# A change to a kernel

A Trainium2 kernel in raw Bass. Each change is traced through the code before it is run; then its result is given, and at the end why.

## The inputs

From the reference program:

~~~python
kernel_name = 'mk_adaln_d4_jaxref_r8_15a42c'
~~~

The reference program's inputs, by name, type and shape:

~~~text
L0_attn_x: float32 [16, 256, 256]
L0_attn_log_decay: float32 [16]
L0_attn_Wq: float32 [256, 256]
L0_attn_Wk: float32 [256, 256]
L0_attn_Wv: float32 [256, 256]
L0_attn_Wo: float32 [256, 256]
L0_attn_Wg1: float32 [256, 16]
L0_attn_Wg2: float32 [16, 256]
L0_attn_norm_w: float32 [256]
L0_ffn_lut: float32 [16]
L0_ffn_gate_idx: int32 [688, 256]
L0_ffn_up_idx: int32 [688, 256]
L0_ffn_down_idx: int32 [256, 688]
L0_c: float32 [16, 256]
L0_wmod: float32 [256, 1536]
L1_attn_Wq: float32 [256, 256]
L1_attn_Wk: float32 [256, 256]
L1_attn_Wv: float32 [256, 256]
L1_attn_Wo: float32 [256, 256]
L1_attn_lq1: float32 [8]
L1_attn_lk1: float32 [8]
L1_attn_lq2: float32 [8]
L1_attn_lk2: float32 [8]
L1_ffn_gate_w: float32 [8, 256]
L1_ffn_expert_w: float32 [8, 256, 256]
L1_ffn_expert_b: float32 [8, 256]
L1_c: float32 [16, 256]
L1_wmod: float32 [256, 1536]
L2_attn_B: float32 [128, 256]
L2_attn_C: float32 [256, 128]
L2_attn_D: float32 [256]
L2_ffn_weight: float32 [256, 256]
L2_ffn_lora_A: float32 [8, 16, 256]
L2_ffn_lora_B: float32 [8, 256, 16]
L2_ffn_router_w: float32 [8, 256]
L2_c: float32 [16, 256]
L2_wmod: float32 [256, 1536]
L3_attn_w_qkv: float32 [256, 768]
L3_attn_w_out: float32 [256, 256]
L3_attn_decay_param: float32 [16]
L3_ffn_select_weight: float32 [8, 256, 8]
L3_ffn_select_mean_diff: float32 [8, 256]
L3_ffn_imp_center: float32 [8]
L3_ffn_imp_slope: float32 [8]
L3_ffn_lora_update: float32 [8, 256, 8]
L3_ffn_lora_degen: float32 [8, 256, 8]
L3_ffn_bias_w: float32 [8, 256]
L3_ffn_debias_w: float32 [8, 256]
L3_c: float32 [16, 256]
L3_wmod: float32 [256, 1536]
~~~

## The kernel

This version passes the check below. Parts that the changes do not touch are left out, as marked.

~~~python
import math
from contextlib import ExitStack
import numpy as np
import concourse.bass as bass
from concourse import mybir
F32 = mybir.dt.float32
F32R = mybir.dt.float32r
BF16 = mybir.dt.bfloat16
I32 = mybir.dt.int32
ALU = mybir.AluOpType
ACT = mybir.ActivationFunctionType
AX = mybir.AxisListType
P = 128
B = 16
T = 256
TT = T // P
D = 256
KH = D // P
LAYERS = 4
SECTIONS = 6
LN_EPS = 1e-5
HEADS = 16
HD = D // HEADS
# ... lines 24 to 31 left out
NS = 64
LORA_SCALE = 2.0
PHASES = ["L0_attn", "L0_ffn", "L1_attn", "L1_ffn", "L2_attn", "L2_ffn", "L3_attn", "L3_ffn"]
# ... lines 35 to 52 left out
        self.sem, self.base, self.per = sem, base, per
# ... lines 54 to 60 left out
class Signals:
    def __init__(self, sig):
        self.stat_raw, self.stat, self.rstd_raw, self.rstd, self.xn = \
            sig("stat_raw"), sig("stat"), sig("rstd_raw"), sig("rstd"), sig("xn")
        self.xT, self.h, self.hfree, self.y, self.x = \
            sig("xT"), sig("h"), sig("hfree"), sig("y"), sig("x")
        self.acc, self.acc0, self.att, self.ax = \
            sig("acc"), sig("acc0"), sig("att"), sig("ax")
        self.bias_ps, self.clip, self.den_ps, self.e, self.ed = \
# ... lines 70 to 84 stand in the diff
        self.parts, self.pick, self.picked, self.prob, self.pv = \
            sig("parts"), sig("pick"), sig("picked"), sig("prob"), sig("pv")
        self.q, self.q_ps, self.qs, self.rden = sig("q"), sig("q_ps"), sig("qs"), sig("rden")
        self.rl, self.rn, self.rn_raw, self.rt, self.scan = \
            sig("rl"), sig("rn"), sig("rn_raw"), sig("rt"), sig("scan")
        self.score, self.se_ps, self.split, self.sq, self.state = \
            sig("score"), sig("se_ps"), sig("split"), sig("sq"), sig("state")
        self.state_ps, self.sumk, self.tk, self.u, self.unit_ps = \
            sig("state_ps"), sig("sumk"), sig("tk"), sig("u"), sig("unit_ps")
        self.v, self.v_ps, self.wx, self.wx_ps, self.y1 = \
            sig("v"), sig("v_ps"), sig("wx"), sig("wx_ps"), sig("y1")
        self.kv = sig("kv")
        self.wide, self.wide_ps = sig("wide"), sig("wide_ps")
        self.h_hi, self.h_lo, self.hid_hi, self.hid_lo = sig("h_hi"), sig("h_lo"), sig("hid_hi"), sig("hid_lo")
        self.y_ps, self.z, self.zT_ps, self.zr, self.zz = \
            sig("y_ps"), sig("z"), sig("zT_ps"), sig("zr"), sig("zz")
def slots(eng, slot, first, steady, last):
    lo, hi = steady
    assert lo % 2 == 0 and hi % 2 == 0 and hi > lo
    for i in range(first, lo):
# ... lines 105 to 110 left out
def layout(**inputs):
# ... lines 112 to 116 left out
    out["c"] = np.ascontiguousarray(np.stack([two(a[f"L{i}_c"].T) for i in range(LAYERS)], 1))
    out["wmod"] = np.stack([a[f"L{i}_wmod"] for i in range(LAYERS)])
    ident = np.eye(P, dtype=f)
    out["ident"] = ident
# ... lines 121 to 150 left out
    out["ident_b"] = ident.astype(bf)
# ... lines 152 to 159 left out
    rows = lambda w: w.transpose(1, 0, 2).reshape(D, NS)
    out["l3_sw"] = two(rows(a["L3_ffn_select_weight"]))
    out["l3_up"] = two(np.concatenate([rows(a["L3_ffn_lora_update"]), np.zeros((D, E), f)], 1))
# ... lines 163 to 173 left out
def build(nc, ins, y_out, first=0, last=8):
    ctx = ExitStack()
    with ctx:
        def sem(name):
            return ctx.enter_context(nc.semaphore(name))
        taken = {}
        def sb(name, shape, dt=F32, stack=ctx):
            taken[stack] = taken.get(stack, 0) + math.prod(shape[1:]) * (2 if dt == BF16 else 4)
            return stack.enter_context(nc.sbuf_tensor(name, shape, dt))
        common = ["stat_raw", "stat", "rstd_raw", "rstd", "xn", "xT", "h", "hfree", "y", "x"]
        per_phase = {
            "L0_attn": {"q_ps": 1, "k_ps": 1, "v_ps": 1, "q": 1, "k": 1, "v": 1, "kg": 1,
                        "gate_ps": 1, "gate": 1, "score": 16, "prob": 16, "pv": 2, "oT": 1,
                        "otok_ps": 1, "u": 1, "sq": 1, "ms": 1, "rn_raw": 1, "rn": 1, "og": 1, "ogT_ps": 1, "ogT": 1,
                        "y_ps": 1, "bits": 1, "leaf": 1, "tree": 3, "pick": 1, "picked": 1},
            "L0_ffn": {"gate_ps": FT - 1, "gate": FT, "hid": FT, "hid_hi": FT, "hid_lo": FT, "h_hi": 1, "h_lo": 1, "y_ps": 1},
            "L1_ffn": {"logit_ps": 1, "lcopy": 1, "rt": 16, "ed": 1, "e": 1, "g": 1, "gT_ps": 1, "gT": 1,
                       "bias_ps": 1, "acc0": 1, "unit_ps": 7, "acc": 16, "h_hi": 1, "h_lo": 1},
            "L2_ffn": {"logit_ps": 1, "lcopy": 1, "rt": 16, "ed": 1, "e": 1, "g": 1, "gT_ps": 1, "gT": 1,
                       "wx_ps": 1, "wx": 1, "ax": 1, "y_ps": 1},
            "L1_attn": {"q_ps": 1, "k_ps": 1, "q": 1, "k": 1, "v": 1, "split": 4, "parts": 2, "max_ps": 24, "max": 24,
                        "msplit": 6, "mparts": 2, "mT_ps": 2, "mT": 2, "score": 24, "prob": 24, "pv": 4, "oT": 4,
                        "otok_ps": 4, "rl": 4, "u": 4, "att": 1, "sq": 1, "ms": 1, "rn_raw": 1, "rn": 1, "og": 1,
                        "ogT_ps": 1, "ogT": 1, "y_ps": 1},
# ... lines 198 to 204 stand in the diff
        names = common + sorted({n for d in per_phase.values() for n in d})
        sems = {n: sem(n) for n in names}
        ga_in = [sem("ga_in0"), sem("ga_in1")]
        base = {n: 0 for n in names}
        sigs = []
        for p in range(first, last):
            per = {n: 1 for n in common} | per_phase.get(PHASES[p], {})
# ... lines 212 to 216 left out
            return ga_in[b.par], v if b.reg is None else b.reg * 8 + v
        x_in = [sem("x_in_first"), sem("x_in_rest")]
        const_in = sem("const_in")
        idx_in = sem("idx_in")
        wmod_in = [sem(f"wmod_in{i}") for i in range(LAYERS)]
        table_in = sem("table_in")
# ... lines 223 to 229 stand in the diff
        scT = sb("scT", [P, LAYERS, KH, B])
        modT = sb("modT", [P, 2 * LAYERS, 2, KH, B])
        hT = [sb(f"hT{i}", [P, KH, T]) for i in range(2)]
        xn = [sb(f"xn{i}", [P, TT, D]) for i in range(2)]
        st6 = [sb(f"st6_{i}", [P, TT, 6]) for i in range(2)]
        mv = [sb(f"mv{i}", [P, TT, 2]) for i in range(2)]
# ... lines 236 to 251 left out
        ga_dram = nc.dram_tensor("ga_dram", (2 * LAYERS, B, D), F32, kind="Internal").ap()
        PS = ctx.enter_context(nc.psum_tensor("PS", [P, 8, 512], F32))
# ... lines 254 to 257 left out
        wbuf = lambda n, shape, k=2, dt=F32: [sb(f"{n}{i}", shape, dt, work) for i in range(k)]
# ... lines 259 to 265 left out
        l1_acc = wbuf("l1_acc", [P, TT, D])
# ... lines 267 to 271 left out
        l2_ax = wbuf("l2_ax", [P, T])
# ... lines 273 to 286 left out
        l3_mx, l3_ht, l3_oms = wbuf("l3_mx", [NS + E, T]), wbuf("l3_ht", [P, TT, D]), wbuf("l3_oms", [P, TT])
        l3_n, l3_z, l3_zz = sb("l3_n", [E, T], F32, work), sb("l3_z", [E, T], F32, work), sb("l3_zz", [NS + E, T], F32, work)
        l3_ez, l3_ee, l3_y1 = sb("l3_ez", [P, TT, E], F32, work), sb("l3_ee", [P, TT, E], F32, work), sb("l3_y1", [P, TT, D], F32, work)
        work.close()
        lut_lo = sb("lut_lo", [P, 2 * KH * INTER + FT * D])
        l2_dd_set = sem("l2_dd_set")
        ffn_size = max(taken[w] for w in taken if w is not ctx)
        beyond = ffn_size - 4 * (2 * KH * INTER + FT * D)
# ... lines 295 to 300 stand in the diff
        l2_b = sb("l2_b", [P, KH, P], F32, work)
        l2_c = sb("l2_c", [P, D], F32, work)
        l2_d = sb("l2_d", [P, KH], F32, work)
        l2_dd = sb("l2_dd", [P, KH, P], F32, work)
        l2_st = [sb(f"l2_st{i}", [P, T], F32, work) for i in range(2)]
        work.close()
        work = ExitStack()
# ... lines 308 to 311 left out
        u_sb, sq_sb, og_sb, ogT_sb = (sb("l0_" + n, [P, TT, D], F32, work) for n in ("u", "sq", "og", "ogT"))
        oT = sb("l0_oT", [P, KH, T], F32, work)
        ms_sb = sb("l0_ms", [P, TT * HEADS], F32, work)
        prob_a, prob_b = wbuf("l0_prob_a", [P, 4, 2, T]), wbuf("l0_prob_b", [P, 4, 2, P])
# ... lines 316 to 327 left out
        qT, kT = wbuf("l0_qT", [P, KH, 2, T]), wbuf("l0_kT", [P, KH, T])
        vpad = wbuf("l0_vpad", [P, TT, HEADS // 2, 4, HD])
        g1T = wbuf("l0_g1T", [HD, T])
        gate = wbuf("l0_gate", [P, TT, D])
# ... lines 332 to 342 left out
        l1_vpad, mparts = wbuf("l1_vpad", [P, TT, HEADS, 32]), wbuf("mparts", [P, TT, P], 2, BF16)
        qk32, qk_rest = sb("qk32", [P, 2, KH * T], F32, work), sb("qk_rest", [P, 2, KH * T], F32, work)
        early_h = taken[work]
        qk_parts = wbuf("qk_parts", [P, 3, 2, KH * T], 2, BF16)
        negmax = wbuf("negmax", [P, TT, 32])
        m_rest = sb("m_rest", [P, TT, 16], F32, work)
        maxT = wbuf("maxT", [48, T], 2, BF16)
        pw = [[wbuf(f"pw{i}_{pr}_", [P, 2, T]) for pr in range(2)] for i in range(2)]
        pz = [wbuf(f"pz{i}_", [P, 4, P]) for i in range(2)]
# ... lines 352 to 357 left out
        before = l0a_size + 512 - 4 * (6 * T + 4 * FT * T + 4 * KH * T)
        work = ExitStack()
        sb("before", [P, before // 4], F32, work)
        act_sb, hid = wbuf("l0f_act", [P, T], 3), wbuf("l0f_hid", [P, T], 3)
        hid_parts = wbuf("l0f_hid_parts", [P, 2, FT, T])
        l0_h_parts = wbuf("l0_h_parts", [P, 2, KH, T])
# ... lines 364 to 369 left out
        h_parts = wbuf("h_parts", [P, 2, KH, T])
# ... lines 371 to 377 left out
        l3_r, l3_e = wbuf("l3_r", [P, KH * T]), wbuf("l3_e", [P, KH * T])
        l3_qk = wbuf("l3_qk", [P, KH, T])
        l3_sk, l3_kv, l3_skv, l3_qs = (sb("l3_" + n, [P, KH, T], F32, work) for n in ("sk", "kv", "skv", "qs"))
        l3_num = wbuf("l3_num", [P, KH, T])
# ... lines 382 to 425 left out
        def ln_transpose(pe, pl, s, b):
# ... lines 427 to 429 left out
            for kh in range(KH):
                for t in range(TT):
                    last_ = pe.transpose(PS[:, 0, kh * T + t * P:kh * T + (t + 1) * P],
                                         xn[b.par][:, t, kh * P:(kh + 1) * P], ident[:, :])
            last_.then_inc(s.xT.sem, 1)
        def modulate(act, pl, s, b):
            sub = first + pl
# ... lines 437 to 439 left out
            for kh in range(KH):
                last_ = act.activation(hT[b.par][:, kh, :], PS[:, 0, kh * T:(kh + 1) * T], ACT.Identity,
                                       bias=modT[:, sub, 0, kh, bass.ds(b.n, 1)],
                                       scale=modT[:, sub, 1, kh, bass.ds(b.n, 1)])
            last_.then_inc(s.h.sem, 1)
        def gate_load(sp, pl, s, b):
            if has(pl, b - 2):
                sp.wait_ge(*s.y(b - 2))
            sp.dma_start(ga_sb[b.par][:, :], ga_dram[first + pl, bass.ds(b.n, 1), :].rearrange("a d -> (a d)")
# ... lines 449 to 458 left out
        def psum_free(pe, pl):
            if pl > 0:
                pe.wait_ge(*sigs[pl - 1].y(Idx(None, B - 1)))
            elif first > 0:
                mod_done(pe)
        def memory_free(eng, pl):
            if pl > 0:
                if first + pl == 1:
                    eng.wait_ge(*sigs[pl - 1].x(Idx(None, B - 1)))
            elif first > 0:
                mod_done(eng)
        def mod_done(eng):
            eng.wait_ge(ga_scr, 16 * LAYERS)
            eng.wait_ge(mod_sems["col"], LAYERS)
        begun = {}
        depth = lambda step, pl: (2 if step in (ln_stats, ln_rstd) else 1) + (1 if first + pl == 2 else 0)
# ... lines 475 to 482 left out
        def further(step, eng, pl, b):
            assert begun.get((step, pl), 0) == b
            step(eng, pl, sigs[pl], Idx(None, b))
            begun[step, pl] = b + 1
        M = mod_sems
        def early(step, eng):
# ... lines 489 to 527 stand in the diff
                dve.tensor_scalar(twice, g, 0.0, 2.0, ALU.is_ge, ALU.mult).then_inc(M["both"], 1)
                dve.tensor_scalar(size, g, -1.0, None, ALU.mult).then_inc(M["sign"], 1)
                dve.wait_ge(M["sign"], i + 1)
                dve.tensor_tensor(size, size, g, ALU.max).then_inc(M["clip"], 1)
                dve.wait_ge(M["clip"], 2 * i + 1)
                dve.tensor_scalar(size, size, 0.25, None, ALU.max).then_inc(M["clip"], 1)
                dve.wait_ge(M["clip"], 2 * i + 2)
# ... lines 535 to 541 stand in the diff
                if i == 0:
                    early(ln_stats, dve)
                    early(ln_apply, dve)
                    if first == 0:
                        dve.wait_ge(setup["exp"], 1)
                        dve.tensor_tensor(l0_decay[:, :, :], l0_decay[:, :, :],
                                          causal[:, :].unsqueeze(1).broadcast_to([P, HEADS, T]), ALU.mult).then_inc(setup["decay"], 1)
        def mod_sync(sp):
            for i in range(LAYERS):
                sp.wait_ge(M["ga"], i + 1)
                sp.dma_start(ga_dram[2 * i:2 * i + 2].rearrange("s b d -> b s d"), g_out[i][:, :, :]).then_inc(ga_scr, 16)
            sp.wait_ge(ga_scr, 16 * LAYERS)
        LOOP0 = (4, 14)
        def bank(i, rows=P):
            return PS[0:rows, i, :]
        JOBS = [(m, r, first_) for m in range(KH) for first_ in (True, False) for r in range(4)]
        N_JOBS = len(JOBS)
# ... lines 559 to 565 stand in the diff
                        last_ = pe.matmul(bank(bk)[:, m * T:(m + 1) * T], l0_w[n][:, kh, m * P:(m + 1) * P],
                                          hT[b.par][:, kh, :], start=kh == 0, stop=kh == 1)
                last_.then_inc(done.sem, 1)
            def project_q(b):
                pe.wait_ge(*s.h(b))
                if (b - 1).ok:
# ... lines 572 to 577 stand in the diff
                if (b - 2).ok:
                    pe.wait_ge(*s.u(b - 2))
                elif (b - 1).ok:
                    pe.wait_ge(*s.kg(b - 1))
                project_T(b, "k", 2, s.k_ps)
            def project_v(b):
                pe.wait_ge(*s.q(b))
# ... lines 585 to 589 left out
            def project_g1(b):
                pe.wait_ge(*s.k(b))
                for kh in range(KH):
                    last_ = pe.matmul(PS[0:HD, 2, 0:T], l0_wg1[:, kh, :], hT[b.par][:, kh, :], start=kh == 0, stop=kh == 1)
                last_.then_inc(s.hfree.sem, 1)
            def project_gate(b):
# ... lines 596 to 600 left out
                last_.then_inc(s.gate_ps.sem, 1)
            def scores(b, jobs):
                for j in jobs:
# ... lines 604 to 611 left out
                    rows_ = slice(32 * r, 32 * r + 32)
# ... lines 613 to 619 left out
            def values(b, m):
                pe.wait_ge(*s.prob(b, 8 * m + 8))
                if m == 0:
                    pe.wait_ge(*s.v(b))
                    if (b - 1).ok:
                        pe.wait_ge(*s.oT(b - 1))
                for kt in range(TT):
                    for side in range(2):
                        for r in range(4):
                            o = PS[32 * r:32 * r + 32, 7, m * T + kt * P:(m + 1) * T]
# ... lines 630 to 633 left out
            def by_token(b, i):
                pe.wait_ge(*s.oT(b))
# ... lines 636 to 639 left out
                for t in range(TT):
                    for m in range(KH):
                        last_ = pe.transpose(bank(2)[:, t * D + m * P:t * D + (m + 1) * P], oT[:, m, t * P:(t + 1) * P], ident[:, :])
                last_.then_inc(s.otok_ps.sem, 1)
            def normed_T(b, i):
                pe.wait_ge(*s.og(b))
                if i.ok:
                    pe.wait_ge(*s.kg(i))
                for kh in range(KH):
                    for t in range(TT):
                        last_ = pe.transpose(bank(2)[:, kh * T + t * P:kh * T + (t + 1) * P],
                                             og_sb[:, t, kh * P:(kh + 1) * P], ident[:, :])
# ... lines 652 to 659 left out
            def slot(i):
# ... lines 661 to 680 left out
                ahead(ln_transpose, pe, pl, i, 1)
# ... lines 682 to 695 left out
        def l0a_scalar(act, pl, s):
            memory_free(act, pl)
            act.wait_ge(setup["lut_step"], 1)
            act.wait_ge(M["col"], LAYERS)
# ... lines 700 to 707 left out
            def slot(i):
# ... lines 709 to 719 left out
                if i.ok:
# ... lines 721 to 728 left out
                    if d.ok:
                        act.wait_ge(*s.gate_ps(d))
                    act.activation(g1T[i.par][:, :], PS[0:HD, 2, 0:T], ACT.Copy).then_inc(s.kg.sem, 1)
                ahead(modulate, act, pl, i, 1)
                if d.ok:
# ... lines 734 to 736 left out
                    act.activation(ogT_sb[:, :, :].rearrange("p k t -> p (k t)"), bank(2), ACT.Copy).then_inc(s.ogT.sem, 1)
                if c.ok:
# ... lines 739 to 741 left out
                    act.activation(oT[:, :, :].rearrange("p m t -> p (m t)"), bank(7), ACT.Copy).then_inc(s.oT.sem, 1)
                if i.ok:
                    act.wait_ge(*s.gate_ps(i))
                    if d.ok:
                        act.wait_ge(*s.u(d))
                    act.activation(gate[i.par][:, :, :].rearrange("p t d -> p (t d)"), bank(1), ACT.Tanh, scale=0.5)\
                       .then_inc(s.gate.sem, 1)
# ... lines 749 to 753 left out
        def l0a_vector(dve, pl, s):
# ... lines 755 to 768 left out
            def choose(b, level):
# ... lines 770 to 775 left out
                both = l0_tree[:, :, :].rearrange("p (j a k) n -> p j a k n", a=2, k=1 << level - 1)
                dve.copy_predicated(both[:, :, 0, 0, :], l0_bits[:, level, :].unsqueeze(1).broadcast_to([P, n, SLICE]),
                                    both[:, :, 1, 0, :]).then_inc(s.tree.sem, 1)
            def chosen_hi(b):
                dve.wait_ge(*s.tree(b, 3))
                if not (b - 1).ok:
                    dve.wait_ge(M["ga"], LAYERS)
# ... lines 783 to 796 left out
            def slot(i):
                c, d = i - 1, i - 2
                if d.ok:
                    dve.wait_ge(*s.otok_ps(d))
                    dve.wait_ge(*s.gate(d))
                    if (d - 1).ok:
                        dve.wait_ge(*s.sq(d - 1))
                        dve.wait_ge(*s.og(d - 1))
                    dve.scalar_tensor_tensor(u_sb[:, :, :].rearrange("p t d -> p (t d)"),
                                             gate[d.par][:, :, :].rearrange("p t d -> p (t d)"), 1.0, bank(2),
# ... lines 807 to 820 left out
                if i.reg is None and i.off == 0:
                    dve.wait_ge(setup["decay"], 1)
                    dve.wait_ge(ga_scr, 16 * LAYERS)
# ... lines 824 to 831 left out
            def mean_square(b):
                dve.wait_ge(*s.sq(b))
                if (b - 1).ok:
                    dve.wait_ge(*s.og(b - 1))
# ... lines 836 to 840 left out
        def l0a_pool(pool, pl, s):
# ... lines 842 to 846 left out
            def group_norm(b):
# ... lines 848 to 854 left out
                pool.tensor_tensor(og_sb[:, :, :].rearrange("p t (h e) -> p (t h) e", e=HD),
                                   u_sb[:, :, :].rearrange("p t (h e) -> p (t h) e", e=HD),
                                   ms_sb[:, :].unsqueeze(2).broadcast_to([P, TT * HEADS, HD]), ALU.mult).then_inc(s.og.sem, 1)
            def slot(i):
# ... lines 859 to 862 left out
                if d.ok:
                    pool.wait_ge(*s.u(d))
                    pool.tensor_tensor(sq_sb[:, :, :], u_sb[:, :, :], u_sb[:, :, :], ALU.mult).then_inc(s.sq.sem, 1)
# ... lines 866 to 880 left out
        def l0f_tensor(pe, pl, s):
            psum_free(pe, pl)
            pe.wait_ge(*sigs[pl - 1].picked(Idx(None, B - 1)))
            def slot(i):
                if i.ok:
                    pe.wait_ge(*s.h_lo(i))
                    for m in range(FT):
                        r = rows_of(m)
                        if m >= 3:
                            pe.wait_ge(*s.hid(i, m - 2))
                        elif (i - 1).ok:
                            pe.wait_ge(*s.hid(i - 1, m + 4))
                        for n, w in enumerate((gate_w, up_w)):
                            for kh in range(KH):
                                last_ = matmul3(pe, PS[0:r, 1 + m % 3, n * T:(n + 1) * T], [x[:, kh, m * P:m * P + r] for x in w],
# ... lines 896 to 898 left out
                        else:
                            last_.then_inc(s.gate_ps.sem, 1)
                        if m == (1 if i.reg is None and i.off == B - 1 else 2):
                            ahead(ln_transpose, pe, pl, i, 1)
# ... lines 903 to 905 left out
                else:
                    ahead(ln_transpose, pe, pl, i, 1)
# ... lines 908 to 920 left out
        def l0f_wait_gu(eng, s, b, m):
            if m == FT - 1:
                eng.wait_ge(*s.hfree(b))
            else:
                eng.wait_ge(*s.gate_ps(b, m + 1))
        def l0f_scalar(act, pl, s):
            memory_free(act, pl)
            def slot(i):
                if i.ok:
                    for m in range(FT):
                        r = rows_of(m)
                        l0f_wait_gu(act, s, i, m)
                        if m >= 3:
                            act.wait_ge(*s.hid(i, m - 2))
                        elif (i - 1).ok:
                            act.wait_ge(*s.hid(i - 1, m + 4))
                        act.activation(act_sb[m % 3][0:r, :], PS[0:r, 1 + m % 3, 0:T], ACT.Silu).then_inc(s.gate.sem, 1)
                        if m == (1 if i.reg is None and i.off == B - 1 else 2):
                            ahead(modulate, act, pl, i, 1)
                        if i.reg is None and i.off == B - 1 and m in (3, 4):
                            l1a_first_eviction(act, sigs[pl + 1], m - 3)
                    if i.reg is None and i.off == B - 1:
                        l1a_first_eviction(act, sigs[pl + 1], 2)
                        further(modulate, act, pl + 1, 1)
                else:
                    ahead(modulate, act, pl, i, 1)
            slots(act, slot, -1, (4, 14), B - 1)
        def l0f_vector(dve, pl, s):
# ... lines 949 to 955 left out
            def slot(i):
# ... lines 957 to 959 left out
                if i.ok:
                    for m in range(FT):
                        r = rows_of(m)
                        dve.wait_ge(*s.gate(i, m + 1))
# ... lines 964 to 967 left out
                        dve.tensor_tensor(hid[m % 3][0:r, :], act_sb[m % 3][0:r, :], PS[0:r, 1 + m % 3, T:2 * T],
                                          ALU.mult).then_inc(s.hid.sem, 1)
# ... lines 970 to 973 left out
                        dve.wait_ge(*s.hid(i, m + 1))
                        split_hi(dve, hid_parts[i.par][0:r, 0, m, :], hid[m % 3][0:r, :]).then_inc(s.hid_hi.sem, 1)
# ... lines 976 to 983 left out
        def l0f_pool(pool, pl, s):
# ... lines 985 to 989 left out
            def slot(i):
                ahead(ln_rstd, pool, pl, i, 2)
                if i.ok:
                    for m in range(FT):
                        r = rows_of(m)
                        pool.wait_ge(*s.hid_hi(i, m + 1))
                        pool.tensor_tensor(hid_parts[i.par][0:r, 1, m, :].bitcast(F32R), hid[m % 3][0:r, :], hid_parts[i.par][0:r, 0, m, :],
# ... lines 997 to 1008 left out
        def l3a_tensor(pe, pl, s):
# ... lines 1010 to 1020 left out
            def denominators(b):
                pe.wait_ge(*s.qs(b))
                if (b - 1).ok:
                    pe.wait_ge(*s.clip(b - 1))
                for t in range(TT):
                    for m in range(KH):
                        at = t * HEADS + m * (P // HD)
                        last_ = pe.matmul(bank(6)[:, at:at + P // HD], l3_qs[:, m, t * P:(t + 1) * P], l3_head[:, :],
                                          start=True, stop=True)
                last_.then_inc(s.den_ps.sem, 1)
            def wide_T(b):
# ... lines 1032 to 1034 left out
                for m in range(KH):
                    for t in range(TT):
                        last_ = pe.transpose(bank(4)[:, m * T + t * P:m * T + (t + 1) * P],
                                             l3_wide[:, t, m * P:(m + 1) * P], ident[:, :])
# ... lines 1039 to 1048 left out
            def slot(i):
# ... lines 1050 to 1057 left out
                ahead(ln_transpose, pe, pl, i, 1)
# ... lines 1059 to 1063 left out
        def l3a_scalar(act, pl, s):
# ... lines 1065 to 1073 left out
            def widen(b):
# ... lines 1075 to 1077 left out
                act.activation(l3_wide[:, :, :].rearrange("p t (h e) -> p (t h) e", e=HD),
                               l3_den[:, :, :].rearrange("p t h -> p (t h)").unsqueeze(2).broadcast_to([P, TT * HEADS, HD]),
                               ACT.Copy).then_inc(s.wide.sem, 1)
            def slot(i):
                if i.ok:
# ... lines 1083 to 1087 left out
                    act.activation(l3_v[:, :], bank(3), ACT.Copy).then_inc(s.v.sem, 1)
                if (i - 1).ok:
                    widen(i - 1)
                ahead(modulate, act, pl, i, 1)
            slots(act, slot, -1, (6, 14), B)
        def l3a_vector(dve, pl, s):
            memory_free(dve, pl)
            def features(i, n, done, ready):
                dve.wait_ge(*ready(i))
                if n == 0 and (i - 1).ok:
                    dve.wait_ge(*s.num(i - 1))
# ... lines 1099 to 1101 left out
            def over_den(b):
# ... lines 1103 to 1106 left out
                dve.tensor_scalar(den, bank(6)[:, 0:TT * HEADS], EPS_DEN, None, ALU.max).then_inc(s.clip.sem, 1)
                dve.wait_ge(*s.clip(b))
                dve.reciprocal(den, den).then_inc(s.rden.sem, 1)
            def slot(i):
# ... lines 1111 to 1131 left out
                if (i - 1).ok:
                    b = i - 1
                    dve.wait_ge(*s.wide_ps(b))
                    dve.wait_ge(*s.num(b))
# ... lines 1136 to 1144 left out
        def l3a_pool(pool, pl, s):
            memory_free(pool, pl)
            def slot(i):
                ahead(ln_rstd, pool, pl, i, 2)
                if i.ok:
# ... lines 1150 to 1163 left out
                    pool.tensor_tensor(l3_num[b.par][:, :, :], l3_qk[0][:, :, :], l3_skv[:, :, :], ALU.mult).then_inc(s.num.sem, 1)
# ... lines 1165 to 1168 left out
        def logit_bank(pl):
            return bank(7 if PHASES[first + pl] == "L2_ffn" else 5)
# ... lines 1171 to 1207 left out
        def route_exp(act, pl, s, b):
            act.wait_ge(*s.ed(b))
            if PHASES[first + pl] == "L3_ffn":
# ... lines 1211 to 1213 left out
        def gates_T(pe, pl, s, b, bk):
# ... lines 1215 to 1217 left out
            for t in range(TT):
                last_ = pe.transpose(PS[0:E, bk, t * P:(t + 1) * P], rt_g[b.par][:, t, :], ident[:, :])
            last_.then_inc(s.gT_ps.sem, 1)
        def gates_T_copy(act, pl, s, b, bk):
            act.wait_ge(*s.gT_ps(b))
            act.activation(rt_gT[:, :], PS[0:E, bk, 0:T], ACT.Copy).then_inc(s.gT.sem, 1)
# ... lines 1224 to 1261 left out
        def l1f_tensor(pe, pl, s):
# ... lines 1263 to 1267 left out
            pe.wait_ge(*before.oT(last_b))
# ... lines 1269 to 1276 left out
            def slot(i):
                b = i
                if i.reg is None and i.off == 0:
                    logits(pe, pl, s, b, l1_gw)
                    pe.wait_ge(*before.y(last_b - 1))
                    further(ln_transpose, pe, pl, 1)
# ... lines 1283 to 1293 left out
                elif b.ok:
                    for u in range(8):
# ... lines 1296 to 1300 left out
                        if u == 3:
                            ahead(ln_transpose, pe, pl, i, 1)
# ... lines 1303 to 1305 left out
        def l1f_scalar(act, pl, s):
            copy_ogT, = left[act.engine]
            memory_free(act, pl)
            def slot(i):
                b = i
                if b.ok:
# ... lines 1312 to 1315 left out
                    act.activation(l1_acc[b.par][:, :, :].rearrange("p t d -> p (t d)"), bank(7), ACT.Copy).then_inc(s.acc0.sem, 1)
                if i.reg is None and i.off == 0:
                    copy_ogT()
                if i.reg is None and i.off == -1:
                    further(modulate, act, pl, 1)
                else:
                    ahead(modulate, act, pl, i, 1)
# ... lines 1323 to 1386 left out
        def l2f_tensor(pe, pl, s):
            psum_free(pe, pl)
            pe.wait_ge(w_in[5], 16 * len(weights[5]))
            def slot(i):
# ... lines 1391 to 1408 left out
                ahead(ln_transpose, pe, pl, i, 1)
# ... lines 1410 to 1420 left out
        def l2f_scalar(act, pl, s):
            memory_free(act, pl)
            def slot(i):
# ... lines 1424 to 1428 left out
                if b.ok:
# ... lines 1430 to 1432 left out
                    act.activation(l2_wx[:, :], bank(2)[:, 0:T], ACT.Copy, scale=LORA_SCALE).then_inc(s.wx.sem, 1)
                ahead(modulate, act, pl, i, 1)
            slots(act, slot, -1, (4, 14), B)
        def l2f_vector(dve, pl, s):
            memory_free(dve, pl)
            def slot(i):
# ... lines 1439 to 1449 left out
                if b.ok:
                    dve.wait_ge(*s.y_ps(b))
                    gated(dve, pl, s, b, PS[:, 3 + 2 * b.par:5 + 2 * b.par, 0:D])
            slots(dve, slot, -2, (4, 14), B)
        def l3f_tensor(pe, pl, s):
            psum_free(pe, pl)
            pe.wait_ge(w_in[7], 16 * len(weights[7]))
            for kh in range(KH):
                pe.matmul(PS[0:NS, 7, 0:E], l3_sw[:, kh, :], l3_md[:, kh, :], start=kh == 0, stop=kh == 1)
# ... lines 1459 to 1462 left out
            def slot(i):
                h = hT[i.par]
                if i.ok:
                    pe.wait_ge(*s.h(i))
                    if (i - 1).ok:
                        pe.wait_ge(*s.mx(i - 1))
# ... lines 1469 to 1472 left out
                    last_.then_inc(s.p_ps.sem, 1)
                if (i - 2).ok:
                    gates_T(pe, pl, s, i - 2, 6)
                if i.ok:
                    if (i - 1).ok:
                        pe.wait_ge(*s.ht(i - 1))
# ... lines 1479 to 1481 left out
                    last_.then_inc(s.htok_ps.sem, 1)
                ahead(ln_transpose, pe, pl, i, 1)
                if (i - 2).ok:
# ... lines 1485 to 1488 left out
                    pe.matmul(PS[0:NS + E, 7, 0:T], l3_e72[:, :], rt_gT[:, :], start=True, stop=True).then_inc(s.se_ps.sem, 1)
                if (i - 1).ok:
# ... lines 1491 to 1497 left out
                    last_.then_inc(s.zT_ps.sem, 1)
# ... lines 1499 to 1507 left out
                if i.ok:
                    pe.wait_ge(*s.sq(i))
# ... lines 1510 to 1518 left out
        def l3f_scalar(act, pl, s):
            memory_free(act, pl)
            act.wait_ge(setup["f_set"], 1)
            def slot(i):
                if i.ok:
# ... lines 1524 to 1527 left out
                    act.wait_ge(*s.p_ps(i))
                    act.activation(l3_sq[0:NS, :], PS[0:NS, 1, 0:T], ACT.Square, bias=l3_c1[:, 0:1]).then_inc(s.sq.sem, 1)
# ... lines 1530 to 1533 left out
                if i.ok:
                    if (i - 2).ok:
                        act.wait_ge(*s.zz(i - 2))
                    act.activation(l3_mx[i.par][:, :], PS[0:NS + E, 1, T:2 * T], ACT.Identity, bias=l3_c0[:, 0:1])\
                       .then_inc(s.mx.sem, 1)
                ahead(modulate, act, pl, i, 1)
                if i.ok:
                    act.wait_ge(*s.htok_ps(i))
                    if (i - 2).ok:
                        act.wait_ge(*s.y1(i - 2))
                    act.activation(l3_ht[i.par][:, :, :].rearrange("p t d -> p (t d)"), bank(2), ACT.Copy).then_inc(s.ht.sem, 1)
            slots(act, slot, -1, (4, 14), B + 1)
        def l3f_vector(dve, pl, s):
# ... lines 1547 to 1562 left out
            def slot(i):
                ahead(ln_apply, dve, pl, i, 1)
                if (i - 1).ok:
                    b = i - 1
                    dve.wait_ge(*s.hfree(b))
                    dve.tensor_scalar(l3_n[:, :], PS[0:E, 3, T:2 * T], l3_md2[:, 0:1], None, ALU.add).then_inc(s.zr.sem, 1)
                    dve.wait_ge(*s.zr(b, 1))
                    dve.reciprocal(l3_n[:, :], l3_n[:, :]).then_inc(s.zr.sem, 1)
                    dve.wait_ge(*s.zr(b, 2))
                    dve.tensor_tensor(l3_n[:, :], l3_n[:, :], PS[0:E, 3, 0:T], ALU.mult).then_inc(s.zr.sem, 1)
                    dve.wait_ge(*s.zr(b, 3))
                    if (b - 1).ok:
                        dve.wait_ge(*s.zT_ps(b - 1))
                    dve.tensor_scalar(l3_z[:, :], l3_n[:, :], l3_cs[:, 0:1], l3_cs[:, 1:2], ALU.subtract, ALU.mult).then_inc(s.z.sem, 1)
                if (i - 1).ok:
                    b = i - 1
                    dve.wait_ge(*s.zT_ps(b))
# ... lines 1580 to 1583 left out
                if (i - 2).ok:
# ... lines 1585 to 1588 left out
                    dve.tensor_tensor(l3_zz[:, :], PS[0:NS + E, 7, 0:T], l3_mx[b.par][:, :], ALU.mult).then_inc(s.zz.sem, 1)
# ... lines 1590 to 1647 left out
        def l1a_first_eviction(act, s, n):
            b = Idx(None, 0)
            act.wait_ge(*(s.k_ps, s.q_ps, s.hfree)[n](b))
            if n == 2:
                act.activation(l1_vpad[0][:, :, :, 0:HD].rearrange("p t h e -> p (t h) e"),
                               bank(7).rearrange("p (t e) -> p t e", e=HD), ACT.Copy).then_inc(s.v.sem, 1)
# ... lines 1654 to 1666 left out
        def l1a_tensor(pe, pl, s):
# ... lines 1668 to 1776 left out
            def values(b, o):
                pe.wait_ge(*s.prob(b, 6 * o + 6))
                if o:
                    pe.wait_ge(*s.oT(b, o))
                elif (b - 1).ok:
                    pe.wait_ge(*s.oT(b - 1))
# ... lines 1783 to 1792 left out
            def by_token(b, n):
                if n == 0:
                    pe.wait_ge(*s.oT(b))
# ... lines 1796 to 1802 left out
            def normed_T(b):
                pe.wait_ge(*s.og(b))
# ... lines 1805 to 1910 left out
        def l1a_scalar(act, pl, s):
# ... lines 1912 to 1915 left out
            def copy_maxT(b, half_):
# ... lines 1917 to 1919 left out
                act.activation(maxT[half_][:, :], PS[0:48, 0, :].bitcast(BF16)[:, 0:T], ACT.Copy).then_inc(s.mT.sem, 1)
# ... lines 1921 to 1930 left out
            def copy_oT(b, o):
# ... lines 1932 to 1934 left out
                act.activation(l1_oT[:, 2 * o:2 * o + 2, :].rearrange("p a t -> p (a t)"), bank(7), ACT.Copy).then_inc(s.oT.sem, 1)
            def copy_ogT(b):
                act.wait_ge(*s.ogT_ps(b))
                act.activation(l1_ogT[:, :, :].rearrange("p k t -> p (k t)"), bank(0), ACT.Copy).then_inc(s.ogT.sem, 1)
            def evict_qk(b, n, ps, done, scale):
# ... lines 1940 to 1945 left out
                act.activation(qk_parts[b.par][:, 0, n, :], bank(0), ACT.Copy, scale=scale).then_inc(done.sem, 1)
            def slot(i):
# ... lines 1948 to 1970 left out
                if c.ok and not first_done(c):
                    act.wait_ge(*s.hfree(c))
                    act.activation(l1_vpad[c.par][:, :, :, 0:HD].rearrange("p t h e -> p (t h) e"),
                                   bank(0).rearrange("p (t e) -> p t e", e=HD), ACT.Copy).then_inc(s.v.sem, 1)
# ... lines 1975 to 1985 left out
        def l1a_vector(dve, pl, s):
# ... lines 1987 to 2017 left out
            def subtract(b):
                dve.wait_ge(*s.u(b))
                if (b - 1).ok:
                    dve.wait_ge(*s.sq(b - 1))
# ... lines 2022 to 2028 left out
            def mean_square(b):
                dve.wait_ge(*s.sq(b))
                dve.tensor_reduce(l1_ms[:, :], l1_sq[:, :, :], AX.X, ALU.add).then_inc(s.ms.sem, 1)
            def norm(b):
# ... lines 2033 to 2035 left out
                dve.tensor_tensor(l1_og[:, :, :].rearrange("p t (h e) -> p (t h) e", e=HD), l1_att[:, :, :],
                                  l1_ms[:, :].unsqueeze(2).broadcast_to([P, TT * HEADS, HD]), ALU.mult).then_inc(s.og.sem, 1)
# ... lines 2038 to 2084 left out
        def l1a_pool(pool, pl, s):
# ... lines 2086 to 2106 left out
            def squares(b):
                pool.wait_ge(*s.att(b))
                pool.tensor_tensor(l1_sq[:, :, :], l1_att[:, :, :], l1_att[:, :, :], ALU.mult).then_inc(s.sq.sem, 1)
# ... lines 2110 to 2190 left out
        def l2a_scalar(act, pl, s):
            memory_free(act, pl)
            def slot(i):
                if i.ok:
# ... lines 2195 to 2197 left out
                    act.activation(l2_st[i.par][:, :], PS[:, 1, 0:T], ACT.Tanh).then_inc(s.state.sem, 1)
# ... lines 2199 to 2226 left out
        rows = lambda x: x.partition_broadcast(P)
# ... lines 2228 to 2246 left out
        def _(sp):
# ... lines 2248 to 2256 left out
            if first == 0:
                for to, src in weights[first]:
                    sp.dma_start(to, src).then_inc(w_in[first], 16)
            mod_sync(sp)
            if first:
                for to, src in weights[first]:
                    sp.dma_start(to, src).then_inc(w_in[first], 16)
            if first == 0:
                sp.wait_ge(M["col_ps"], LAYERS)
# ... lines 2266 to 2323 left out
def declare_and_build(nc, arrays, first=0, last=8):
# ... lines 2325 to 2335 left out
~~~

## The check

Each version is built for the chip and then run in the instruction-level simulator with its race detector on. The run must end, and the outputs must be finite and agree with the reference within bounds. A version can fail by a data race, a semaphore race, a deadlock, NaN or inf, wrong values, a read of memory that it has not written, or a refusal by the build. The simulator fills memory that was never written with NaN and refuses most reads of bytes that still belong to an earlier tile.

## Change 1, to the kernel above

~~~diff
--- before.py
+++ after.py
@@ -70,15 +70,15 @@
             sig("bias_ps"), sig("clip"), sig("den_ps"), sig("e"), sig("ed")
         self.ek, self.eq, self.g, self.gT, self.gT_ps = \
             sig("ek"), sig("eq"), sig("g"), sig("gT"), sig("gT_ps")
-        self.gate, self.gate_ps, self.hid, self.hsq, self.ht = \
-            sig("gate"), sig("gate_ps"), sig("hid"), sig("hsq"), sig("ht")
+        self.gate, self.gate_ps, self.hid, self.ht = \
+            sig("gate"), sig("gate_ps"), sig("hid"), sig("ht")
         self.htok_ps, self.k, self.k_ps, self.kg = sig("htok_ps"), sig("k"), sig("k_ps"), sig("kg")
         self.lcopy, self.logit_ps, self.mT, self.mT_ps, self.max = \
             sig("lcopy"), sig("logit_ps"), sig("mT"), sig("mT_ps"), sig("max")
         self.max_ps, self.mparts, self.ms, self.msplit, self.mx = \
             sig("max_ps"), sig("mparts"), sig("ms"), sig("msplit"), sig("mx")
-        self.n_ps, self.num, self.o, self.oT, self.og = \
-            sig("n_ps"), sig("num"), sig("o"), sig("oT"), sig("og")
+        self.num, self.o, self.oT, self.og = \
+            sig("num"), sig("o"), sig("oT"), sig("og")
         self.ogT, self.ogT_ps, self.oms, self.otok_ps, self.p_ps = \
             sig("ogT"), sig("ogT_ps"), sig("oms"), sig("otok_ps"), sig("p_ps")
         self.bits, self.leaf, self.tree = sig("bits"), sig("leaf"), sig("tree")
@@ -198,7 +198,7 @@
             "L3_attn": {"q_ps": 1, "k_ps": 1, "q": 1, "k": 1, "eq": 1, "ek": 1, "v": 1, "kv": 1, "scan": 1, "sumk": 1,
                         "num": 1, "qs": 1, "den_ps": 1, "clip": 1, "rden": 1, "wide": 1, "wide_ps": 1, "o": 1,
                         "y_ps": 1},
-            "L3_ffn": {"p_ps": 1, "htok_ps": 1, "hsq": 1, "sq": 1, "mx": 1, "ht": 1, "n_ps": 1, "zr": 3, "z": 1, "zT_ps": 1,
+            "L3_ffn": {"p_ps": 1, "htok_ps": 1, "sq": 1, "mx": 1, "ht": 1, "zr": 3, "z": 1, "zT_ps": 1,
                        "tk": 7, "ed": 1, "e": 1, "g": 1, "oms": 1, "gT_ps": 1, "gT": 1, "se_ps": 1, "zz": 1, "y_ps": 1, "y1": 2},
             "L2_attn": {"state_ps": 1, "state": 1},
         }
@@ -223,7 +223,7 @@
         ga_scr = sem("ga_scratch")
         w_in = [sem(f"w_in_{p}") for p in range(8)]
         out_done = sem("out_done")
-        mod_sems = {n: sem("mod_" + n) for n in ("silu", "rows_ps", "col_ps", "col", "sign", "clip", "both", "ga")}
+        mod_sems = {n: sem("mod_" + n) for n in ("silu", "rows_ps", "row", "col_ps", "col", "sign", "clip", "both", "ga")}
         X = sb("X", [P, B, TT, D])
         ident = sb("ident", [P, P])
         cT = sb("cT", [P, LAYERS, KH, B])
@@ -295,6 +295,7 @@
         work = ExitStack()
         wmod = [sb(f"wmod{i}", [P, KH, SECTIONS * D], F32, work) for i in range(LAYERS)]
         g_out = [sb(f"g_out{i}", [B, 2, D], F32, work) for i in range(LAYERS)]
+        mod_row = wbuf("mod_row", [P, 2, D])
         work.close()
         work = ExitStack()
         sb(f"beyond{len(taken)}", [P, beyond // 4], F32, work)
@@ -489,39 +490,61 @@
             if first == 0:
                 step(eng, 0, sigs[0], Idx(None, 0))
                 begun[step, 0] = 1
+        ROW_BANK = (1, 2, 7, 1)
         def mod_tensor(pe):
             pe.wait_ge(const_in, 16 * n_const)
             pe.wait_ge(M["silu"], 1)
-            for i in range(LAYERS):
+            def rows(i):
                 w = wmod[i][:, :, :].rearrange("p k (s d) -> p k s d", s=SECTIONS)
                 pe.wait_ge(wmod_in[i], 16)
+                if i >= 3:
+                    pe.wait_ge(M["ga"], i - 2)
+                    pe.wait_ge(M["row"], i - 2)
                 for kh in range(KH):
-                    last_ = pe.matmul(PS[0:B, 1 + i, :], scT[:, i, kh, :], w[:, kh, 2:SECTIONS:3, :],
-                                      start=kh == 0, stop=kh == KH - 1)
+                    for r, of in ((0, slice(2, SECTIONS, 3)), (64, slice(0, 2)), (96, slice(3, 5))):
+                        last_ = pe.matmul(PS[r:r + B, ROW_BANK[i], :], scT[:, i, kh, :], w[:, kh, of, :],
+                                          start=kh == 0, stop=kh == KH - 1)
                 last_.then_inc(M["rows_ps"], 1)
-                if i >= 3:
-                    pe.wait_ge(M["col"], i - 2)
-                for sub in range(2):
-                    for c in range(2):
-                        for m in range(KH):
-                            at = ((sub * 2 + c) * KH + m) * B
-                            for kh in range(KH):
-                                last_ = pe.matmul(PS[:, 5 + i % 3, at:at + B], w[:, kh, 3 * sub + c, m * P:(m + 1) * P], scT[:, i, kh, :],
-                                                  start=kh == 0, stop=kh == KH - 1)
+            def columns(i):
+                pe.wait_ge(M["row"], i + 1)
+                if i >= 2:
+                    pe.wait_ge(M["col"], i - 1)
+                for c in range(2):
+                    for m in range(KH):
+                        for sub in range(2):
+                            at, r = (c * KH + m) * B, 64 + 32 * sub
+                            last_ = pe.transpose(PS[:, 3 + 2 * (i % 2) + sub, at:at + B], mod_row[i % 2][r:r + B, c, m * P:(m + 1) * P],
+                                                 ident[r:r + B, r:r + B])
                 last_.then_inc(M["col_ps"], 1)
-                if i == 1:
-                    early(ln_transpose, pe)
+            rows(0)
+            columns(0)
+            rows(1)
+            early(ln_transpose, pe)
+            for i in range(2, LAYERS):
+                rows(i)
+                columns(i - 1)
+            columns(LAYERS - 1)
         def mod_scalar(act):
             act.wait_ge(const_in, 16 * n_const)
             act.activation(scT[:, :, :, :], cT[:, :, :, :], ACT.Silu).then_inc(M["silu"], 1)
             if first == 0:
                 l0a_tables(act)
-                act.wait_ge(M["col"], 1)
-            early(modulate, act)
+            def row(i):
+                act.wait_ge(M["rows_ps"], i + 1)
+                if i >= 2:
+                    act.wait_ge(M["col_ps"], i - 1)
+                for r in (64, 96):
+                    last_ = act.activation(mod_row[i % 2][r:r + B, :, :].rearrange("p c d -> p (c d)"), PS[r:r + B, ROW_BANK[i], :], ACT.Copy)
+                last_.then_inc(M["row"], 1)
+            for i in range(LAYERS):
+                row(i)
+                if i == 1 and first == 0:
+                    act.wait_ge(M["col"], 1)
+                    early(modulate, act)
         def mod_vector(dve):
             for i in range(LAYERS):
                 dve.wait_ge(M["rows_ps"], i + 1)
-                g = PS[0:B, 1 + i, :].rearrange("p (s d) -> p s d", s=2)
+                g = PS[0:B, ROW_BANK[i], :].rearrange("p (s d) -> p s d", s=2)
                 size, twice = y_sb[0][0:B], y_sb[1][0:B]
                 if i:
                     dve.wait_ge(M["ga"], i)
@@ -535,7 +558,7 @@
                 dve.wait_ge(M["both"], i + 1)
                 dve.scalar_tensor_tensor(g_out[i][:, :, :], twice, -1.0, size, ALU.add, ALU.mult).then_inc(M["ga"], 1)
                 dve.wait_ge(M["col_ps"], i + 1)
-                cols = PS[:, 5 + i % 3, 0:8 * B].rearrange("p (s c k) -> p s c k", s=2, c=2)
+                cols = PS[:, 3 + 2 * (i % 2):5 + 2 * (i % 2), 0:4 * B].rearrange("p s (c k) -> p s c k", c=2)
                 to = modT[:, 2 * i:2 * i + 2, :, :, :].rearrange("p s c k b -> p s c (k b)")
                 dve.tensor_copy(to[:, :, 0, :], cols[:, :, 0, :])
                 dve.tensor_scalar(to[:, :, 1, :], cols[:, :, 1, :], 1.0, None, ALU.add).then_inc(M["col"], 1)
@@ -559,7 +582,7 @@
         def l0a_tensor(pe, pl, s):
             pe.wait_ge(w_in[0], 16 * len(weights[0]))
             pe.wait_ge(setup["pads"], 1)
-            pe.wait_ge(M["ga"], LAYERS)
+            pe.wait_ge(M["ga"], 2)
             def project_T(b, n, bk, done):
                 for m in range(KH):
                     for kh in range(KH):
@@ -572,6 +595,7 @@
                     pe.wait_ge(*s.gate(b - 1))
                 project_T(b, "q", 1, s.q_ps)
                 if not (b - 1).ok:
+                    pe.wait_ge(M["ga"], LAYERS)
                     pe.wait_ge(M["col"], LAYERS)
                     pe.wait_ge(setup["wo"], 1)
             def project_k(b):
~~~

### Trace

1. Hunks in order.
 - `Signals`: `hsq` and `n_ps` are dropped.
 - `per_phase["L3_ffn"]`: the same two names go.
 - `mod_sems`: gains `row`.
 - Work set of `wmod`/`g_out`: gains `mod_row`, two buffers [128, 2, 256] F32.
 - `mod_tensor`: row products now go to quadrants 0, 64 and 96 of banks `ROW_BANK = (1, 2, 7, 1)`, and columns come from transposes into banks 3 to 6.
 - `mod_scalar`: gains `row(i)`, PSUM to `mod_row`.
 - `mod_vector`: `g` and `cols` read the new banks.
 - `l0a_tensor`: the entry wait falls from `ga >= 4` to `ga >= 2`.
 - `project_q`: `ga >= LAYERS` is added after the q product.

2. Names and semaphores. Does a printed line still use `s.hsq` or `s.n_ps`? None does; `l3f_scalar` and `l3f_vector` use `sq`, `zr`, `hfree`. Some of their bodies are left out. Two semaphores go and one arrives, so the count falls by one.

3. Shapes of `rows(i)`. `w[:, kh, 2:6:3, :]` takes sections 2 and 5, `slice(0, 2)` takes 0 and 1, `slice(3, 5)` takes 3 and 4; each gives 2 x 256 = 512 columns, one bank. Output rows are 0:16, 64:80, 96:112. Do three groups open at once in one bank clear each other through `start=kh == 0`? The Trainium skill's PSUM page puts the zero region at bank x 32-partition quadrant, and these lie in quadrants 0, 2 and 3. Each accumulates apart. All contract over 128 partitions, so no two row tiles meet there.

4. Shapes of `columns(i)`. Input `mod_row[i % 2][r:r + B, c, m*128:...]` is [16, 128] and output is [128, 16]. `ident[r:r+16, r:r+16]` is a diagonal block, so an identity, with partitions matching the input. Could row tiles 64 and 96 collide in a bank? `sub` 0 goes to bank 3 + 2*(i%2) and `sub` 1 to the next, so they have different banks. Offset `(c*2+m)*16` fills 0..63. `cols` reads `0:4 * B` of the two banks as (s, c, k), with c of 2 and k = 32 holding (m, b), which matches `to`. Values agree with the old `3 * sub + c`: r=64 holds 0 and 1, r=96 holds 3 and 4.

5. Who fills `mod_row` before the transposes? `row(i)` waits `rows_ps >= i+1`, copies 64:80 and then 96:112, and the second increments `row`; `columns(i)` waits `row >= i+1`. ScalarE is a strict FIFO, with the increment on the later of the two copies. Reuse: `row(2)` waits `col_ps >= 1`, which is `columns(0)` finished; `row(3)` waits `col_ps >= 2`. No slot is overwritten early.

6. Banks 3 to 6. `columns(2)` reuses 3 and 4 after `col >= 1`, `columns(3)` reuses 5 and 6 after `col >= 2`. The `col` increment sits on the second of the two VectorE reads. In order, these hold. Bank 0 remains for `ln_transpose`; bank 7 is written once, by `rows(2)`.

7. Does the startup cycle close on itself? PE: rows 0, then columns 0 (needs `row` 1). ScalarE gives that after `l0a_tables`, whose body is left out. DVE iteration 0 gives `ga` 1 and, after `col_ps` 1, `col` 1, then `early(ln_apply)`. PE rows 1, `ln_transpose`. ScalarE `row(1)`, `col >= 1`, `modulate`. PE rows 2, columns 1 (`row` 2); rows 3 needs `ga` 1 and `row` 1; columns 2 needs `row` 3, `col` 1; columns 3 needs `row` 4, `col` 2. Every producer precedes its consumer, so there is no deadlock in the printed lines.

8. Space. The set is 4 x 12288 + 4 x 2048 + 2 x 2048 x 1 = 49152 + 8192 + 4096 = 61440 bytes, up 4096. Could the new top overlap an L0 weight or pad loaded early? The L0 layout at lines 308 to 311 and 316 to 327 is left out, so the overlap cannot be decided here. ScalarE's L0 writes in `l0a_scalar` stand behind `col >= LAYERS`, which covers the last read of `mod_row`.

9. Bank 1 during the start. Accesses in iteration order: `rows(0)` writes it; DVE iteration 0 reads rows 0:16 until `ga` 1; ScalarE reads until `row` 1. `rows(3)` waits `ga >= 1` and `row >= 1`, then writes it again. That reuse is ordered. Then DVE iteration 3 reads `g = PS[0:B, ROW_BANK[3], :]`, bank 1, in `tensor_scalar(twice, g...)`, `tensor_scalar(size, g...)` and `tensor_tensor(size, size, g...)`. Those reads are known finished only at `ga` 4 (or at `both`/`clip` counts of that iteration, on which PE does not wait).

10. Who writes bank 1 next? `l0a_tensor` runs `project_T(b, "q", 1, s.q_ps)`, i.e. `bank(1)`, all 128 partitions and 512 columns. Before it PE waits for `w_in[0]`, `pads`, `M["ga"] >= 2`, and `s.h(0)`. The new `pe.wait_ge(M["ga"], LAYERS)` stands after `project_T`, so it protects k and later products only.

11. Does anything else order the q product behind DVE iteration 3? PE's last setup piece, `columns(3)`, waits `row >= 4` (ScalarE's read of bank 1, rows 64 up, closed) and `col >= 2` (DVE iteration 1). `ga >= 2` is also iteration 1. `h(0)` comes from the `early(modulate, act)` placed after `row(1)`, which needs `col >= 1` and `xT` from iteration 0. The weight DMA of `weights[0]` is issued before `mod_sync`. The pool's `pads` step and part of the prologue slot are left out; nothing printed ties them to `ga` 4.

12. Concrete schedule. DVE in iteration 2 must itself wait for `col_ps >= 3`, so it enters iteration 3 only after `columns(2)`. PE meanwhile issues `columns(3)`, sixteen-column transposes, and, if weights and pads are in, the q product. DVE still has two column evictions of iteration 2 and three reads of `g` ahead. The PE write of bank 1, quadrant 0 and the DVE reads are unordered; the old code had `ga >= LAYERS` here. The PSUM page calls a PE write beside a VectorE access of one bank and quadrant a collision. If q wins, the gate rows of layer 3 would also be wrong.

13. Banks 2 and 7 afterwards. k writes bank 2 after `ga >= 4`, and bank 7's users (`values`) come later too. The q-side scores come after `project_q`. Nothing further opens.

14. Weighing. Layout, arithmetic, transposes and the handshake over `mod_row` hold. The fault is the first q product overwriting bank 1 with only `ga >= 2` known, while VectorE's read of layer 3's rows in bank 1 completes only with `ga` 4. The race detector should report it ahead of any value difference. Remaining doubt lies in the omitted pool setup and prologue, which might add an order. The forecast is a data race.

Verdict before the run: it fails with a data race (chance of passing: 12 in 100).

### Result

The version failed with a data race.

~~~text
PsumBankConflict: PSUM bank conflict (core 0): DVE READ(PS) and the earlier PE WRITE(PS) both use PSUM bank 1, partitions 0-31, and nothing orders them: the earlier instruction is PE instruction #64 and engine DVE is only synchronized with PE instructions through #52.
Prior Instruction I-10181 :  PE Matmult out=[dt.float32@PS_set+768:[[4096, 128], [1, 256]]] in=[dt.float32@hT0_set+256:[[512, 128], [1, 256]], dt.float32@l0_wq_set+384:[[512, 128], [1, 128]]] start_tensor_calc=False stop_tensor_calc=True tile_size=(128, 128) tile_position=(0, 0)  update:S[q_ps]++1
Current Instruction I-5095 : DVE TensorScalarPtr wait:S[mod_ga]>=3 out=[dt.float32@y_sb1_set:[[512, 16], [1, 512]]] in=[dt.float32@PS_set+512:[[4096, 16], [1, 512]], 0, 2] op0=AluOpType.is_ge reverse0=False op1=AluOpType.mult reverse1=False apply_transpose=False is_tensor_scalar_addr=False is_scalar_tensor_tensor=False is_tensor_tensor_scan=False negate_second_output=False  update:S[mod_both]++1
~~~

## Trying a fix

Steps 9 to 12 found it: PE #64 is the `q_ps` product in bank 1, and the DVE `is_ge` read behind `mod_ga>=3` is layer 3's `g`. Layer 3's rows must leave bank 1; bank 2 is free after `ga` 2 and `row` 2, and its next product follows `ga >= LAYERS`.

~~~diff
--- before.py
+++ after.py
@@ -491,5 +491,5 @@
                 step(eng, 0, sigs[0], Idx(None, 0))
                 begun[step, 0] = 1
-        ROW_BANK = (1, 2, 7, 1)
+        ROW_BANK = (1, 2, 7, 2)
         def mod_tensor(pe):
             pe.wait_ge(const_in, 16 * n_const)
@@ -499,6 +499,6 @@
                 pe.wait_ge(wmod_in[i], 16)
                 if i >= 3:
-                    pe.wait_ge(M["ga"], i - 2)
-                    pe.wait_ge(M["row"], i - 2)
+                    pe.wait_ge(M["ga"], i - 1)
+                    pe.wait_ge(M["row"], i - 1)
                 for kh in range(KH):
                     for r, of in ((0, slice(2, SECTIONS, 3)), (64, slice(0, 2)), (96, slice(3, 5))):
~~~

Bank 1 then holds only layer 0's rows, finished by `ga` 1 and `row` 1, so the early q product is safe. `rows(3)` waits for counts 2, both produced from `rows(1)` and `columns(0)`, so no cycle forms. The k product in bank 2 stands behind `ga >= LAYERS`. The remaining risk is an overlap of `mod_row` with left-out buffers, or a left-out early user of bank 2; the run got past the first uses of `mod_row`, which makes the former less likely. Chance of passing: 88 in 100.

The patched version passed the check.

The run confirms that the fault is cured in the simulator; the patched version was not run on a chip. The q product keeps its early place. Given up is only that `rows(3)` now waits for DVE's iteration 1, not iteration 0; its `row` wait adds nothing, since `columns(1)` already waits for `row` 2. The entry wait `pe.wait_ge(M["ga"], 2)` is redundant, and was so before the fix: `columns(3)` already waits for `col` 2, which VectorE gives after `ga` 2. That no early user of bank 2 is left out was a guess, which the pass supports.

## Why change 1 failed

A quadrant of a PSUM bank may pass to a writer on another engine only when that write is ordered, directly or through a chain of waits, after the last read of it. Before the change the row banks were `1 + i`, so bank 1 held layer 0 and layer 3 had bank 4, and PE waited for `M["ga"]` at `LAYERS` before any q product.

A chip could be harmed too: the Trainium skill's PSUM page says that a TensorE write at the same time as a VectorE read of one bank and quadrant raises an error, and that the colliding read mostly gets wrong data. The overlap itself was not run.

The trace in hindsight. The forecast was right. Steps 9 and 10 decided it, and they hold. Steps 8 and 11 rested on left-out lines. The message settles step 11: nothing unseen orders the pair. It does not settle the overlap doubt of step 8; the patched version keeps `mod_row` and passes, which shows only that the simulator did not object. For step 12, the message lists the q write as the earlier instruction, so q did come first in the simulated order; the run reports no gate values, so wrong rows were not shown.

To carry over. When setup buffers move to other PSUM banks and an entry wait is lowered or moved later, list the last setup reads of each bank on every engine, and check that the first product writing that bank is still ordered after those reads.
